# A change to a kernel

A Trainium2 kernel in raw Bass. Each change is traced through the code before it is run; then its result is given, and at the end why.

## The inputs

The reference program's inputs, by name, type and shape:

~~~text
x: float32 [6250, 128]
src: int32 [100000]
dst: int32 [100000]
edge_attr_128: float32 [100000, 128]
edge_attr_64: float32 [100000, 64]
L0_gnn_W: float32 [128, 128]
L0_gnn_att_src: float32 [128]
L0_gnn_att_dst: float32 [128]
L0_gnn_bias: float32 [128]
L0_gnn_We: float32 [64, 128]
L0_gnn_be: float32 [128]
L1_gnn_Wn: float32 [128, 128]
L1_gnn_We1: float32 [128, 128]
L1_gnn_be1: float32 [128]
L1_gnn_We2: float32 [128, 128]
L1_gnn_be2: float32 [128]
L1_gnn_W2: float32 [128, 128]
L1_gnn_b2: float32 [128]
L1_gnn_W3: float32 [128, 128]
L1_gnn_b3: float32 [128]
L2_gnn_W: float32 [128, 128]
L2_gnn_b: float32 [128]
L3_gnn_W1: float32 [128, 128]
L3_gnn_b1: float32 [128]
L3_gnn_W2: float32 [128, 128]
L3_gnn_b2: float32 [128]
~~~

## The kernel

This version passes the check below. Parts that the changes do not touch are left out, as marked.

~~~python
from contextlib import ExitStack
import concourse.bass as bass
from concourse import mybir
F32, BF16, I32, U32, U8 = mybir.dt.float32, mybir.dt.bfloat16, mybir.dt.int32, mybir.dt.uint32, mybir.dt.uint8
ALU = mybir.AluOpType
ACT = mybir.ActivationFunctionType
AX = mybir.AxisListType
P = 128
N, E, D = 6250, 100000, 128
NB = -(-N // P)
LAST = N - (NB - 1) * P
FULL = (NB - 1) * P
GRP = 4
STEPS = -(-(E // P + 1 + NB - 1) // GRP) * GRP
TICKS = STEPS // GRP
SG = -(-STEPS // P)
SW = SG * P
EW = STEPS * P
LOGN = 17
PLACES = 1 << LOGN
SF = PLACES // P
LOGF = SF.bit_length() - 1
LP = -(-E // SF)
LREST = E - (LP - 1) * SF
NO_NODE = 7000
SRC_BITS, EID_BITS = 13, 17
KEY_BASE = 0x40000000
KEY_MASK = KEY_BASE - 1
PAD_KEY = 0x7F000000
SIGN = 0x80000000
BIG = float(2 ** 100)
LOG2 = 0.6931471824645996
SLOPE = 0.2
EPS = 1e-5
RT = 14
GT = 4
GW = GT * GRP
RING = RT * GRP
SPAN = 4 * GW
ARENA_WORDS = 30056 + GRP * P + 8
BAD_SRC = 8000
FT = 6
MT = 4
LT = 4
HN = 4
ACT_BELOW = 29
CHUNKS = -(-E // P)
FTICKS = -(-CHUNKS // GRP)
EC = FTICKS * GRP * P
HT = 9
SETS = [list(range(b, min(b + GRP, NB))) for b in range(0, NB, GRP)]
NS = len(SETS)
PSETS = [list(range(q, q + GRP)) for q in range(0, 44, GRP)] + [[44, 45, 46], [47, 48]]
MOST_STEPS = (E + NB * (P - 1)) // P
READY = [STEPS if q[-1] >= NB - 2 else -(-MOST_STEPS * (q[-1] + 1) // (NB - 1) // GRP) * GRP for q in PSETS]
DUE = [n // GRP for n in READY]
AFTER = 18
assert len(PSETS) == NS and PSETS[-1][-1] == NB - 1 and max(READY) == STEPS
TRIOS = [list(range(b, min(b + 3, NB))) for b in range(0, NB, 3)]
PARTS = {4: (0, 12), 8: (12, 24), 12: (24, 36), 15: (36, 45), len(TRIOS): (45, NB + 1)}
class Count:
    def __init__(self, sem):
        self.sem, self.n = sem, 0
    def __call__(self, ins):
        ins.then_inc(self.sem, 1)
        self.n += 1
        return self.n
# ... lines 68 to 81 left out
PLAN = sort_plan()
def span(n):
    return SETS[n][0], SETS[n][-1] + 1
def width(n):
    return len(SETS[n]) * P
def pspan(n):
    return PSETS[n][0], PSETS[n][-1] + 1
def pwidth(n):
    return len(PSETS[n]) * P
def due(turn, lag):
    return [n for n in range(NS) if DUE[n] + lag == turn]
def run(generator):
    for _ in generator:
        pass
def weave(pieces, background, turns):
    live = list(pieces)
    left = list(turns)
    turn = 0
    while live or any(left):
        live = [g for g in live if next(g, "end") != "end"]
        turn += 1
        for k, gen in enumerate(background):
            if left[k] and (turn % 3 == 1 or not live):
                left[k] -= 1
                next(gen, None)
def background_turns(t):
    return (1, 1 + (t % 5 == 0))
def build_program(nc, A, out):
    with ExitStack() as ctx:
        def sb(name, shape, dt=F32):
            return ctx.enter_context(nc.sbuf_tensor(name, shape, dt))
        def dram(name, shape, dt=F32):
            return nc.dram_tensor(name, shape, dt, kind="Internal").ap()
        def sem(name):
            return ctx.enter_context(nc.semaphore(name))
        arena = sb("arena", [P, ARENA_WORDS])
        taken = [0]
        def part(shape, dt=F32):
            parts, free = shape[0], 1
            for n in shape[1:]:
                free *= n
            words = -(-free * {BF16: 2, U8: 1}.get(dt, 4) // 4)
            at = taken[0]
            taken[0] = at + words
            assert taken[0] <= ARENA_WORDS, taken[0]
            view = arena[0:parts, at:at + words].bitcast(dt)[:, 0:free]
            if len(shape) == 3:
                view = view.rearrange("p (a b) -> p a b", a=shape[1])
            return view
        bank = [ctx.enter_context(nc.psum_tensor(f"bank{i}", [P, 512], F32)) for i in range(8)]
# ... lines 132 to 145 left out
        x_sb = sb("x_sb", [P, NB, D])
        MATS = ("L0_gnn_W", "L1_gnn_Wn", "L1_gnn_We1", "L1_gnn_We2", "L1_gnn_W2", "L1_gnn_W3",
                "L2_gnn_W", "L3_gnn_W1", "L3_gnn_W2")
        ROWS = ("L0_gnn_att_src", "L0_gnn_att_dst", "L0_gnn_bias", "L1_gnn_be2", "L1_gnn_b3",
                "L2_gnn_b", "L3_gnn_b2")
        COLS = ("L1_gnn_be1", "L1_gnn_b2", "L3_gnn_b1")
        mats = {name: sb("w_" + name, [P, D]) for name in MATS}
        rows = {name: sb("r_" + name, [P, D]) for name in ROWS}
        cols = {name: sb("c_" + name, [P, 1]) for name in COLS}
        WEIGHTS_IN = 16 * (len(MATS) + len(ROWS) + len(COLS))
        acc = sb("acc", [P, NB + 1, D + 2])
# ... lines 157 to 181 left out
        inv_den = sb("inv_den", [P, NB])
# ... lines 183 to 245 left out
        res = [part([P, GRP, D]) for _ in range(4)]
        xb = [part([P, GRP, D]) for _ in range(2)]
# ... lines 248 to 250 left out
        xn = part([P, NB + 1, D])
# ... lines 252 to 296 left out
        f_hidden, f_log, f_plus, f_done, f_made = (
            sem("filter_" + n) for n in ("hidden", "log", "plus", "done", "made"))
        f_out = [sem(f"filter_out{k}") for k in range(2)]
        fold_made = sem("fold_made")
        l_in = [sem(f"places_in{k}") for k in range(2)]
        m_hot, m_spread, m_made = (sem("message_" + n) for n in ("hot", "spread", "made"))
        m_out = [sem(f"message_out{k}") for k in range(MT)]
        (hot_turned, masked, max_taken, dst_put, parts_split, hot_made, paired, pair_taken,
         edge_made, weight_made, scale_made, hot_weighted, product_done, summed) = (
            sem("gat_" + n) for n in ("hot_turned", "masked", "max_taken", "dst_put", "parts_split",
                                      "hot_made", "paired", "pair_taken", "edge_made", "weight_made",
                                      "scale_made", "hot_weighted", "product_done", "summed"))
        vec = sem("vector_own")
        degree_turned, degree_kept, degree_summed, degree_rooted = (
            sem("degree_" + n) for n in ("turned", "kept", "summed", "rooted"))
        fold_done, fold_taken, gcn_w_turned, gcn_w_kept = (
            sem(n) for n in ("fold_done", "fold_taken", "gcn_w_turned", "gcn_w_kept"))
        acc_zeroed = sem("acc_zeroed")
        n1_res, n1_x, n1_turned, n1_kept, n1_done, n1_rows = (
            sem("n1_" + n) for n in ("res", "x", "turned", "kept", "done", "rows"))
        (n2_turned, n2_kept, n2_first, n2_log, n2_plus, n2_second, n2_res, n2_taken, n2_x, n2_xturned,
         n2_xkept, n2_third, n2_rows) = (
            sem("n2_" + n) for n in ("turned", "kept", "first", "log", "plus", "second", "res", "taken",
                                     "x", "xturned", "xkept", "third", "rows"))
        table_out, shifted = sem("table_out"), sem("shifted")
        plain_hot, plain_product, plain_summed = sem("plain_hot"), sem("plain_product"), sem("plain_summed")
        n3_x, n3_acc = sem("n3_x"), sem("n3_acc")
        n4_turned, n4_kept, n4_first, n4_relu, n4_second, n4_res, n4_taken, n4_x = (
            sem("n4_" + n) for n in ("turned", "kept", "first", "relu", "second", "res", "taken", "x"))
        out_written = sem("out_written")
        IOTAS, CONSTANTS = 5, 3
        LAYERS = {"gat": 0, "cf": 1, "gcn": 2, "gin": 3}
        laps = [len(range(k, TICKS, RT)) for k in range(RT)]
        def slot(t, s=0):
            return (t % RT) * GRP + s
        def ring_value(layer, t):
            k = t % RT
            return 16 * GRP * (LAYERS[layer] * laps[k] + t // RT + 1)
        def spread_bank(n):
            return bank[(0, 1, 4, 5)[n % 4]]
        def f_value(n):
            k = n % FT
            return 16 * (len(range(k % 3, FTICKS if k < 3 else TICKS, 3)) + GRP * (n // FT + 1))
        def sum_place(t, s):
            if s == 0:
                return bank[6 + t % 2][:, 0:D + 1]
            return bank[4 + t % 2][:, (s - 1) * (D + 2):(s - 1) * (D + 2) + D + 1]
        pair_place = bank[6][:, 2 * P:2 * P + 6 * GW]
        def steps_before(at):
            return sum(2 if kind == "flip" else kind == "pair" for kind, _ in PLAN[:at])
        steps_of_v = {}
        def vector(e):
            own = Count(vec)
            own_unsorted = Count(sem("vector_unsorted"))
            def after(n):
                e.wait_ge(vec, n)
            def make_keys(hi, lo, lo_bits, own):
                t = own(e.memset(keys[0][:, :].bitcast(I32), PAD_KEY))
                k0 = keys[0][0:LP, :]
                e.wait_ge(index_loaded, 48)
                e.wait_ge(ahead_loaded, 96)
                e.wait_ge(own.sem, t)
                t = own(e.tensor_scalar(k0, hi[:, :], lo_bits, KEY_BASE, ALU.logical_shift_left, ALU.bitwise_or))
                e.wait_ge(own.sem, t)
                return own(e.tensor_tensor(k0, k0, lo, ALU.bitwise_or))
# ... lines 362 to 393 left out
            def clear_below(i):
                e.memset(below[i][:, 0:1], float(SF)).then_inc(below_cleared, 1)
# ... lines 396 to 514 left out
            for k in ("dst", "src"):
                e.memset(list_index[k][:, :].bitcast(I32), NO_NODE).then_inc(cleared, 1)
            e.memset(x_sb[:, NB - 1, :], 0.0).then_inc(cleared, 1)
            e.memset(ahead.bitcast(I32), NO_NODE).then_inc(cleared, 1)
            e.wait_ge(iotas, IOTAS)
# ... lines 520 to 634 left out
            for n in range(len(TRIOS) + 1):
# ... lines 636 to 641 left out
                if n:
# ... lines 643 to 647 left out
                    if b1 == NB:
                        after(q)
                        e.tensor_tensor(acc[:, NB - 1, D + 1:D + 2], acc[:, NB - 1, D + 1:D + 2], pad_col[:, :], ALU.add)
                    e.tensor_copy(dst_part[:, b0:b1], v[:, :, D + 1]).then_inc(table_put, 1)
            run(table_of_steps)
            e.wait_ge(table_put, len(TRIOS))
# ... lines 654 to 677 left out
            def block_registers(which, t):
                if t % 4 == 0:
                    e.load(block_regs, blk_int[which][:, t * GRP:t * GRP + 16])
            def block_sum(i, wid):
                b = e.snap(block_regs[i % 16], min_val=0, max_val=NB)
                return acc[:, bass.ds(b, 1), 0:wid].rearrange("p o d -> p (o d)")
            def gat_turn(t):
                e.wait_ge(local_row_in[t % 3], 16 * (t // 3 + 1))
                if t >= HT:
                    e.wait_ge(paired, (t - HT) // GT + 1)
                e.tensor_scalar(hot_t[t % HT][:, :], local_row[t % 3][:, :], iota_part[:, 0:1], None, ALU.is_equal
                                ).then_inc(hot_turned, 1)
                yield
            def gat_top(t):
                q = t % GT * GRP
                e.wait_ge(masked, t + 1)
                e.tensor_reduce(small["top"][:, t // GT % 2, q:q + GRP],
                                bank[2][:, :].rearrange("p (s n) -> p s n", s=GRP), AX.X, ALU.max
                                ).then_inc(max_taken, 1)
                yield
# ... lines 698 to 765 left out
            def gat_hot(t):
                i = t * GRP
                if t > 2:
                    e.wait_ge(product_done, t - 2)
                e.tensor_tensor(hot[t % 3][:, :, :], iota_free[:, :].unsqueeze(1).to_broadcast([P, GRP, P]),
                                local[0][:, i:i + GRP].unsqueeze(2).to_broadcast([P, GRP, P]),
                                ALU.is_equal).then_inc(hot_made, 1)
                yield
# ... lines 774 to 788 left out
            def f_plus_of(u):
                yield
                e.wait_ge(f_log, u + 1)
                e.scalar_tensor_tensor(magn[u % 2][:, :], bank[0][:, :], neg_col["L1_gnn_be1"][:, 0:1],
                                       magn[u % 2][:, :], ALU.max, ALU.add).then_inc(f_plus, 1)
                yield
# ... lines 795 to 818 left out
            def count_second():
                clear_below(1)
                yield
# ... lines 822 to 835 left out
            def gat_over():
                e.wait_ge(summed, STEPS)
                e.wait_ge(win_taken, 8)
                for k in range(2):
                    e.wait_ge(f_out[k], 16 * FTICKS // 2)
            def stats_of(n, mean):
                for k, b in enumerate(SETS[n]):
                    t = own(e.bn_stats(stats[:, b, :], res[n % 4][:, k, :]))
                after(t)
                for b in SETS[n]:
                    i = e.bn_aggr(moments[:, b, :], stats[:, b, :])
                i.then_inc(mean, 1)
            def shift_of(n, rs):
                b0, b1 = span(n)
                e.wait_ge(rs, n + 1)
                e.scalar_tensor_tensor(shift[:, b0:b1], moments[:, b0:b1, 0], -1.0, rstd[:, b0:b1], ALU.mult, ALU.mult
                                       ).then_inc(shifted, 1)
            def add_row(n, row):
                b0, b1 = span(n)
                return own(e.tensor_tensor(x_sb[:, b0:b1, :], x_sb[:, b0:b1, :],
                                           row[:, :].unsqueeze(1).to_broadcast([P, b1 - b0, D]), ALU.add))
            gat_over()
            t = own(e.tensor_scalar(inv_den[:, :], acc[:, 0:NB, D], 1e-16, None, ALU.add))
            after(t)
            own(e.reciprocal(inv_den[:, :], inv_den[:, :]))
            for t in range(NS + 3):
                n = t - 2
                if 0 <= n < NS:
                    shift_of(n, roots_made)
                n = t
                if n < NS:
                    b0, b1 = span(n)
                    q = own(e.tensor_tensor(xb[n % 2][:, 0:b1 - b0, :], x_sb[:, b0:b1, :],
                                            rows["L0_gnn_bias"][:, :].unsqueeze(1).to_broadcast([P, b1 - b0, D]),
                                            ALU.add))
                    after(q)
                    if n >= 4:
                        e.wait_ge(n1_x, n - 3)
                    for k, b in enumerate(SETS[n]):
                        i = e.scalar_tensor_tensor(res[n % 4][:, k, :], acc[:, b, 0:D], inv_den[:, b:b + 1],
                                                   xb[n % 2][:, k, :], ALU.mult, ALU.add)
                    i.then_inc(n1_res, 1)
                    e.wait_ge(n1_res, n + 1)
                    stats_of(n, means_made)
            def plain_sum(which, t, product, sums, base):
                block_registers(which, t)
                e.wait_ge(product, base // GRP + t + 1)
                for s in range(GRP):
                    i = t * GRP + s
                    if base + i:
                        e.wait_ge(sums, base + i)
                    a = block_sum(i, D)
                    e.tensor_tensor(a, a, bank[6 + t % 2][:, s * P:(s + 1) * P], ALU.add).then_inc(sums, 1)
                    yield
            order_regs = [e.register(f"order_reg{k}").__enter__() for k in range(GRP)]
            def blocks_of(which, n):
                q0, q1 = pspan(n)
                e.load(order_regs[0:q1 - q0], order_int[which][:, q0:q1])
                return [e.snap(r, min_val=0, max_val=NB - 1) for r in order_regs[0:q1 - q0]]
            def row_of(src, b):
                return src[:, bass.ds(b, 1), 0:D].rearrange("p o d -> p (o d)")
            def set_stats(n):
                for k, q in enumerate(PSETS[n]):
                    t = own(e.bn_stats(stats[:, q, :], res[n % 4][:, k, :]))
                after(t)
                for q in PSETS[n]:
                    i = e.bn_aggr(moments[:, q, :], stats[:, q, :])
                i.then_inc(means_made, 1)
            def set_shift(n, stage):
                q0, q1 = pspan(n)
                e.wait_ge(roots_made, stage * NS + n + 1)
                e.scalar_tensor_tensor(shift[:, q0:q1], moments[:, q0:q1, 0], -1.0, rstd[:, q0:q1], ALU.mult, ALU.mult
                                       ).then_inc(shifted, 1)
            def plain_layer(which, base, row, finish):
                added = None
                for t in range(TICKS + 3 + AFTER):
                    if 1 <= t <= NS:
                        added = add_row(t - 1, row)
                    if 0 <= t - 3 < TICKS:
                        run(plain_sum(which, t - 3, plain_product, plain_summed, base))
                    n = t - 1
                    if 0 <= n < TICKS:
                        i = n * GRP
                        if base // GRP + n > 1:
                            e.wait_ge(plain_product, base // GRP + n - 1)
                        e.tensor_tensor(hot[n % 2][:, :, :], iota_free[:, :].unsqueeze(1).to_broadcast([P, GRP, P]),
                                        local[which][:, i:i + GRP].unsqueeze(2).to_broadcast([P, GRP, P]),
                                        ALU.is_equal).then_inc(plain_hot, 1)
                    finish(t - 3, added)
# ... lines 925 to 981 left out
            for t in range(TICKS + 3):
                n = t - 3
                if n >= 0:
                    e.wait_ge(m_spread, n + 1)
                    e.wait_ge(f_in[n % FT], f_value(n))
                    if n >= MT:
                        e.wait_ge(m_out[n % MT], 16 * (n // MT))
                    e.tensor_tensor(message[n % MT][:, :, :], spread_bank(n)[:, :].rearrange("p (s d) -> p s d", s=GRP),
                                    filter_in[n % FT][:, :, :], ALU.mult).then_inc(m_made, 1)
                n = t
                if n < TICKS:
# ... lines 993 to 1006 left out
            e.tensor_copy(deg_t[:, 4:SG, :], bank[1][:, 0:(SG - 4) * P].rearrange("p (g n) -> p g n", n=P)
                          ).then_inc(degree_kept, 1)
            e.wait_ge(acc_zeroed, NS + 1)
            plain_layer(1, 0, half_row, finish_second)
            e.wait_ge(n2_rows, NS)
            e.wait_ge(n2_x, 2 * NS)
            e.wait_ge(table_out, 16 * NB)
            plain_layer(0, STEPS, rows["L2_gnn_b"], finish_third)
            e.wait_ge(n3_acc, NS)
            e.wait_ge(table_out, 2 * 16 * NB)
            plain_layer(0, 2 * STEPS, rows["L3_gnn_b2"], finish_fourth)
        def scalar(e):
            own = Count(sem("scalar_own"))
            def count_below(i, index, last):
                e.wait_ge(index_loaded, 48)
                if i:
                    e.wait_ge(ahead_loaded, 96)
                e.wait_ge(off_bias_made, 1)
                e.wait_ge(below_cleared, i + 1)
                for b in range(1, last + 1):
                    if i * ACT_BELOW + b > 1:
                        e.wait_ge(counted, i * ACT_BELOW + b - 1)
                    e.activation(sign_junk[:, :], index[:, :], ACT.Sign, bias=off_bias[0:LP, b:b + 1],
                                 accum_out=below[i][:, b:b + 1]).then_inc(counted, 1)
                    yield
# ... lines 1032 to 1089 left out
            e.dma_start(x_sb[:, 0:NB - 1, :], A["x"][0:FULL, :].rearrange("(b p) d -> p b d", p=P)
                        ).then_inc(x_loaded, 16)
            e.dma_start(x_sb[0:LAST, NB - 1, :], A["x"][FULL:N, :]).then_inc(x_loaded, 16)
            run(count_below(0, list_index["dst"], ACT_BELOW))
            e.wait_ge(gcn_w_turned, 1)
# ... lines 1095 to 1116 left out
            def gat_dst(g):
                i, c = g * GW, g * GW % SPAN
                if g >= SPAN // GW:
                    e.wait_ge(paired, g - SPAN // GW + 1)
                e.copy(parts[:, 0, 0, c + 1:c + 1 + GW], a_dst[:, i:i + GW]).then_inc(dst_put, 1)
            def gat_weight(g):
                r = g % 2
                weight, edge2 = small["weight"][:, r, :], small["edge2"][:, r, :]
                e.wait_ge(edge_made, g + 1)
                q = own(e.activation(edge2, edge2, ACT.Relu, scale=-1.0))
                e.wait_ge(own.sem, q)
                e.activation(weight, edge2, ACT.Exp, scale=-1.0).then_inc(weight_made, 1)
                if g >= 2:
                    e.wait_ge(summed, (g - 1) * GW)
                e.activation(small["scale"][:, r, :], small["drop"][:, r, :], ACT.Exp).then_inc(scale_made, 1)
            def gat_weigh(t):
                weight = small["weight"][:, t // GT % 2, t % GT * GRP:(t % GT + 1) * GRP]
                e.wait_ge(weight_made, t // GT + 1)
                e.wait_ge(hot_made, t + 1)
                for s in range(GRP):
                    ins = e.activation(hot[t % 3][:, s, :], hot[t % 3][:, s, :], ACT.Copy, scale=weight[:, s:s + 1])
                ins.then_inc(hot_weighted, 1)
            def second_list():
                for _ in range(4):
                    yield
                yield from sort_keys(1)
            def softplus(n, wid, m, bk, col, done, free, log_made):
                e.wait_ge(done, n + 1)
                if n > 1:
                    e.wait_ge(free, n - 1)
                q = own(e.activation(m[n % 2][:, 0:wid], bk[:, 0:wid], ACT.Abs, bias=cols[col][:, 0:1]))
                e.wait_ge(own.sem, q)
                q = own(e.activation(m[n % 2][:, 0:wid], m[n % 2][:, 0:wid], ACT.Exp, scale=-1.0))
                e.wait_ge(own.sem, q)
                e.activation(m[n % 2][:, 0:wid], m[n % 2][:, 0:wid], ACT.Ln, bias=1.0).then_inc(log_made, 1)
            def f_made_of(u):
                e.wait_ge(f_done, u + 1)
                if u > 1:
                    e.wait_ge(f_out[u % 2], 16 * (u // 2))
                e.copy(filters[u % 2][:, :, :], bank[1][:, :].rearrange("p (s d) -> p s d", s=GRP)).then_inc(f_made, 1)
            def f_soft(u):
                softplus(u, GRP * P, magn, bank[0], "L1_gnn_be1", f_hidden, f_done, f_log)
# ... lines 1159 to 1172 left out
            def root(n, mean, rs):
                b0, b1 = span(n)
                e.wait_ge(mean, n + 1)
                q = own(e.activation(rstd[:, b0:b1], moments[:, b0:b1, 1], ACT.Ln, bias=eps_col[:, 0:1]))
                e.wait_ge(own.sem, q)
                e.activation(rstd[:, b0:b1], rstd[:, b0:b1], ACT.Exp, scale=-0.5).then_inc(rs, 1)
            def first_normed(n):
                e.wait_ge(shifted, n + 1)
                for k, b in enumerate(SETS[n]):
                    ins = e.activation(x_sb[:, b, :], res[n % 4][:, k, :], ACT.Identity, scale=rstd[:, b:b + 1],
                                       bias=shift[:, b:b + 1])
                ins.then_inc(n1_x, 1)
            def keep(n, buf, bk, turned, used, kept):
                e.wait_ge(turned, n + 1)
                if n > 1:
                    e.wait_ge(used, n - 1)
                e.copy(buf[n % 2][:, 0:width(n)], bk[:, 0:width(n)]).then_inc(kept, 1)
            for t in range(NS + 9):
                n = t - 8
                if 0 <= n < NS:
                    b0, b1 = span(n)
                    e.wait_ge(n1_done, n + 1)
                    e.copy(xn[:, b0:b1, :],
                           bank[6 + n % 2][:, 0:width(n)].rearrange("p (b d) -> p b d", d=D)).then_inc(n1_rows, 1)
                n = t - 6
                if 0 <= n < NS:
                    keep(n, xt, bank[4 + n % 2], n1_turned, n1_done, n1_kept)
                n = t - 3
                if 0 <= n < NS:
                    first_normed(n)
                n = t - 1
                if 0 <= n < NS:
                    root(n, means_made, roots_made)
            e.wait_ge(start_in, 80)
            starts = [e.register(f"start_reg_a{k}").__enter__() for k in range(16)]
            for n in range(TICKS):
                if n >= FT:
                    e.wait_ge(m_made, n - FT + 1)
                if n % 4 == 0:
                    e.load(starts, start_row[:, n * GRP:n * GRP + 16])
                for s in range(GRP // 2, GRP):
                    at = e.snap(starts[(n * GRP + s) % 16], min_val=0, max_val=2 * EW - P)
                    e.dma_start(filter_in[n % FT][:, s, :], filter_table[bass.ds(at, P), :]
                                ).then_inc(f_in[n % FT], 16)
            e.wait_ge(degree_summed, 1)
            q = own(e.activation(inv_sqrt_deg[:, :], bank[2][:, 0:NB], ACT.Ln, bias=1.0))
            e.wait_ge(own.sem, q)
            e.activation(inv_sqrt_deg[:, :], inv_sqrt_deg[:, :], ACT.Exp, scale=-0.5).then_inc(degree_rooted, 1)
            order_regs = [e.register(f"order_reg_a{k}").__enter__() for k in range(GRP)]
            def set_root(n, stage):
                q0, q1 = pspan(n)
                e.wait_ge(means_made, stage * NS + n + 1)
                q = own(e.activation(rstd[:, q0:q1], moments[:, q0:q1, 1], ACT.Ln, bias=eps_col[:, 0:1]))
                e.wait_ge(own.sem, q)
                e.activation(rstd[:, q0:q1], rstd[:, q0:q1], ACT.Exp, scale=-0.5).then_inc(roots_made, 1)
            def blocks_of(which, n):
                q0, q1 = pspan(n)
                e.load(order_regs[0:q1 - q0], order_int[which][:, q0:q1])
                return [e.snap(r, min_val=0, max_val=NB - 1) for r in order_regs[0:q1 - q0]]
            def row_of(src, b):
                return src[:, bass.ds(b, 1), 0:D].rearrange("p o d -> p (o d)")
            def set_taken(n, which, base, free, taken):
                blocks = blocks_of(which, n)
                e.wait_ge(plain_summed, base + READY[n])
                if n >= 4:
                    e.wait_ge(*free)
                for k, b in enumerate(blocks):
                    ins = e.copy(res[n % 4][:, k, :], row_of(acc, b))
                ins.then_inc(taken, 1)
            def normed(n, k, to):
                q = PSETS[n][k]
                return e.activation(to, res[n % 4][:, k, :], ACT.Identity, scale=rstd[:, q:q + 1], bias=shift[:, q:q + 1])
            def set_keep(n, buf, bk, turned, used, kept):
                e.wait_ge(turned, n + 1)
                if n > 1:
                    e.wait_ge(used, n - 1)
                e.copy(buf[n % 2][:, 0:pwidth(n)], bk[:, 0:pwidth(n)]).then_inc(kept, 1)
            for t in range(TICKS + AFTER):
                for n in due(t, 8):
                    set_keep(n, third_buf, bank[5], n2_xturned, n2_third, n2_xkept)
                for n in due(t, 6):
                    e.wait_ge(shifted, NS + n + 1)
                    if n > 1:
                        e.wait_ge(n2_xturned, n - 1)
# ... lines 1257 to 1270 left out
            for t in range(TICKS + AFTER):
                for n in due(t, 2):
                    blocks = blocks_of(0, n)
                    e.wait_ge(shifted, 2 * NS + n + 1)
                    for k, b in enumerate(blocks):
                        ins = normed(n, k, row_of(x_sb, b))
# ... lines 1277 to 1282 left out
            for t in range(TICKS + AFTER):
                for n in due(t, 5):
                    blocks = blocks_of(0, n)
                    e.wait_ge(shifted, 3 * NS + n + 1)
                    for k, b in enumerate(blocks):
                        ins = normed(n, k, row_of(x_sb, b))
# ... lines 1289 to 1302 left out
        def tensor(e):
# ... lines 1304 to 1415 left out
            def gat_mask(t):
                e.wait_ge(hot_turned, t + 1)
                bk = bank[2]
                if t:
                    e.wait_ge(max_taken, t)
                e.wait_ge(ring[t % RT], ring_value("gat", t))
                for s in range(GRP):
                    e.matmul(bk[:, s * P:(s + 1) * P], gathered[:, slot(t, s), D + 1:D + 2].to_broadcast([P, P]),
                             ident[:, :], start=(s == 0), stop=False, is_transpose=True)
                e.matmul(bk[:, :], far[:, :], hot_t[t % HT][:, :], start=False, stop=True).then_inc(masked, 1)
            def gat_pair(g):
                e.wait_ge(parts_split, g + 1)
                if g:
                    e.wait_ge(pair_taken, g)
                if g > 1:
                    e.wait_ge(summed, (g * GT - 6) * GRP + 1)
                for j in range(GW):
                    t, s, c = g * GT + j // GRP, j % GRP, (g * GW + j) % SPAN + 1
                    o = pair_place[:, 6 * j:6 * j + 6].rearrange("p (k a) -> p k a", a=2)
                    ins = e.matmul(o, hot_t[t % HT][:, s * P:(s + 1) * P], upper[:, :, :, c], start=True, stop=True)
                ins.then_inc(paired, 1)
            def gat_product(t):
                e.wait_ge(hot_weighted, t + 1)
                if t > 1:
                    e.wait_ge(summed, (t - 1) * GRP)
                if t % GT == 2:
                    e.wait_ge(pair_taken, min(t // GT + 2, TICKS // GT))
                for s in range(GRP):
                    ins = e.matmul(sum_place(t, s), hot[t % 3][:, s, :], gathered[:, slot(t, s), 0:D + 1],
                                   start=True, stop=True)
                ins.then_inc(product_done, 1)
            def f_filter(u):
                e.wait_ge(f_plus, u + 1)
                if u:
                    e.wait_ge(f_made, u)
                for s in range(GRP):
                    e.matmul(bank[1][:, s * P:(s + 1) * P], ones_b[:, :], bias_parts[:, :], start=True, stop=False)
                    ins = e.matmul(bank[1][:, s * P:(s + 1) * P], magn[u % 2][:, s * P:(s + 1) * P],
                                   mats["L1_gnn_We2"][:, :], start=False, stop=True)
                ins.then_inc(f_done, 1)
            def f_hidden_of(u):
                e.wait_ge(edge_in[u % 3], 16 * (u // 3 + 1))
                if u:
                    e.wait_ge(f_plus, u)
                e.matmul(bank[0][:, :], mats["L1_gnn_We1"][:, :], edge_t[u % 3][:, :], start=True, stop=True
                         ).then_inc(f_hidden, 1)
            def second_list():
                for _ in range(4):
                    yield
                yield from sort_keys(1)
                yield
                yield from step_table(1)
# ... lines 1468 to 1479 left out
            e.wait_ge(win_taken, 8)
            def turn(n, bk, src, kept, lag, turned):
                if n >= lag:
                    e.wait_ge(kept, n - lag + 1)
                for k, b in enumerate(SETS[n]):
                    ins = e.transpose(bk[:, k * P:(k + 1) * P], src[:, b, 0:D], ident[:, :])
                ins.then_inc(turned, 1)
            def times(n, bk, buf, mat, done):
                for k in range(len(SETS[n])):
                    ins = e.matmul(bk[:, k * P:(k + 1) * P], buf[n % 2][:, k * P:(k + 1) * P], mat[:, :],
                                   start=True, stop=True)
                ins.then_inc(done, 1)
            for t in range(NS + 8):
                n = t - 7
                if 0 <= n < NS:
                    e.wait_ge(n1_kept, n + 1)
                    if n > 1:
                        e.wait_ge(n1_rows, n - 1)
                    times(n, bank[6 + n % 2], xt, mats["L1_gnn_Wn"], n1_done)
                n = t - 5
                if 0 <= n < NS:
                    e.wait_ge(n1_x, n + 1)
                    turn(n, bank[4 + n % 2], x_sb, n1_kept, 2, n1_turned)
            e.wait_ge(n1_rows, NS)
            e.wait_ge(acc_zeroed, NS + 1)
            blocks = [e.register(f"block_reg_t{k}").__enter__() for k in range(16)]
            for n in range(TICKS):
                if n % 4 == 0:
                    e.load(blocks, blk_int[0][:, n * GRP:n * GRP + 16])
                e.wait_ge(m_hot, n + 1)
                if n > 3:
                    e.wait_ge(m_made, n - 3)
                for s in range(GRP):
                    b = e.snap(blocks[(n * GRP + s) % 16], min_val=0, max_val=NB)
                    ins = e.matmul(spread_bank(n)[:, s * P:(s + 1) * P], hot_n[n % HN][:, s * P:(s + 1) * P],
                                   xn[:, bass.ds(b, 1), :].rearrange("p o d -> p (o d)"), start=True, stop=True)
                ins.then_inc(m_spread, 1)
            def set_turn(n, bk, src, turned):
                for k in range(len(PSETS[n])):
                    ins = e.transpose(bk[:, k * P:(k + 1) * P], src[:, k, :], ident[:, :])
                ins.then_inc(turned, 1)
            def set_times(n, bk, buf, mat, done):
                for k in range(len(PSETS[n])):
                    ins = e.matmul(bk[:, k * P:(k + 1) * P], buf[n % 2][:, k * P:(k + 1) * P], mat[:, :],
                                   start=True, stop=True)
                ins.then_inc(done, 1)
            def finish_second(t):
                for n in due(t, 9):
# ... lines 1528 to 1567 left out
            def no_finish(t):
                pass
            def plain_layer(layer, base, finish):
                for n in range(TICKS + AFTER):
                    finish(n)
                    if n >= TICKS:
                        continue
                    e.wait_ge(plain_hot, base + n + 1)
                    e.wait_ge(ring[n % RT], ring_value(layer, n))
                    if base + n > 1:
                        e.wait_ge(plain_summed, (base + n - 1) * GRP)
                    for s in range(GRP):
                        ins = e.matmul(bank[6 + n % 2][:, s * P:(s + 1) * P], hot[n % 2][:, s, :],
                                       gathered[:, slot(n, s), 0:D], start=True, stop=True)
                    ins.then_inc(plain_product, 1)
            e.wait_ge(m_hot, TICKS)
            e.wait_ge(m_made, TICKS)
            for g in range(SG):
                ins = e.transpose(bank[g // 4][:, (g % 4) * P:(g % 4 + 1) * P], degree_part[:, g * P:(g + 1) * P],
# ... lines 1587 to 1595 left out
        def gpsimd(e):
            def gather(dst, table, index, done):
                e.indirect_dma_start(out=dst, out_offset=None, in_=table,
                                     in_offset=bass.IndirectOffsetOnAxis(ap=index, axis=0)).then_inc(done, 16)
            def windows(i):
                e.wait_ge(starts_made, (1, 3)[i])
                e.wait_ge(list_out, 16 * (i + 1))
                for g in range(SG):
                    gather(window[:, g * P:(g + 1) * P], sorted_keys[i].rearrange("(n o) -> n o", o=1),
                           start_u[:, g:g + 1], windows_in)
# ... lines 1606 to 1612 left out
            def second_list():
                for _ in range(4):
                    yield
                for kind, _ in PLAN:
                    if kind == "flip":
                        yield
                    yield
                yield
                for _ in range(12):
                    yield
                windows(1)
            e.wait_ge(gat_table_out, 16 * len(PARTS))
            e.wait_ge(win_taken, 4)
            background = [iter(()), second_list()]
            for t in range(TICKS):
                weave([], background, background_turns(t))
                if t >= RT:
                    e.wait_ge(product_done, t - RT + 1)
                for s in range(GRP):
                    i = t * GRP + s
                    gather(gathered[:, slot(t, s), :], gat_table, pick[0][:, i:i + 1], ring[t % RT])
            for g in background:
                run(g)
            for n in range(NS):
                b0, b1 = span(n)
                e.wait_ge(n1_res, n + 1)
                e.memset(acc[:, b0:b1, 0:D], 0.0).then_inc(acc_zeroed, 1)
            e.memset(xn[:, NB, :], 0.0).then_inc(acc_zeroed, 1)
            def plain_layer(table, which, base):
                for t in range(TICKS):
                    if t >= RT:
                        e.wait_ge(plain_product, base + t - RT + 1)
                    for s in range(GRP):
                        i = t * GRP + s
                        gather(gathered[:, slot(t, s), 0:D], table, pick[which][:, i:i + 1], ring[t % RT])
            e.wait_ge(local_out, 16)
            flat_local = local_rows.rearrange("(o s) -> o s", o=1)
            messages = message_table.rearrange("(p f) d -> p f d", p=P)
            def places_in(b):
                if b > 1:
                    e.wait_ge(m_hot, (b - 1) * LT)
                e.dma_start(local_in[b % 2][:, :],
                            flat_local[:, b * LT * GRP * P:(b + 1) * LT * GRP * P].to_broadcast([P, LT * GRP * P])
                            ).then_inc(l_in[b % 2], 16)
            places_in(0)
            places_in(1)
            for k in range(2):
                e.wait_ge(f_out[k], 16 * FTICKS // 2)
            e.wait_ge(start_in, 80)
            e.wait_ge(summed, STEPS)
            e.wait_ge(win_taken, 8)
            for t in range(TICKS + 4):
                if t % LT == 1 and 1 < t // LT + 1 < TICKS // LT:
                    places_in(t // LT + 1)
                n = t - 4
                if n >= 0:
                    e.wait_ge(m_made, n + 1)
                    e.dma_start(messages[:, n * GRP:(n + 1) * GRP, :], message[n % MT][:, :, :]
                                ).then_inc(m_out[n % MT], 16)
            for k in range(MT):
                e.wait_ge(m_out[k], 16 * len(range(k, TICKS, MT)))
            plain_layer(message_table, 1, 0)
            e.wait_ge(plain_summed, STEPS)
            e.wait_ge(table_out, 16 * NB)
            plain_layer(node_table[0], 0, TICKS)
            e.wait_ge(plain_summed, 2 * STEPS)
            e.wait_ge(table_out, 2 * 16 * NB)
            plain_layer(node_table[1], 0, 2 * TICKS)
        def sync(e):
            MAIN = LP // 16 * 16
            def row_in(tile, flat, done):
                e.dma_start(tile[0:MAIN, :], flat[0:MAIN * SF].rearrange("(p f) -> p f", f=SF)).then_inc(done, 16)
                e.dma_start(tile[MAIN:LP - 1, :], flat[MAIN * SF:(LP - 1) * SF].rearrange("(p f) -> p f", f=SF)
                            ).then_inc(done, 16)
                last = flat.shape[0] - (LP - 1) * SF
                e.dma_start(tile[LP - 1:LP, 0:last], flat[(LP - 1) * SF:].rearrange("(p f) -> p f", p=1)
                            ).then_inc(done, 16)
            e.wait_ge(cleared, 1)
            row_in(list_index["dst"][:, :].bitcast(I32), A["dst"], index_loaded)
# ... lines 1692 to 1710 left out
            def edges_in(u):
                if u > 2:
                    e.wait_ge(f_hidden, u - 2)
                e.dma_start(edge_t[u % 3][:, :], A["edge_cols"][:, u * GRP * P:(u + 1) * GRP * P]
                            ).then_inc(edge_in[u % 3], 16)
            def places_in(t):
                if t >= 3:
                    e.wait_ge(hot_turned, t - 2)
                e.dma_start(local_row[t % 3][:, :],
                            flat_local[:, t * GRP * P:(t + 1) * GRP * P].to_broadcast([P, GRP * P])
                            ).then_inc(local_row_in[t % 3], 16)
            def filters_out(u):
                e.wait_ge(f_made, u + 1)
                e.dma_start(filter_table[u * GRP * P:(u + 1) * GRP * P, :].rearrange("(s p) d -> p s d", p=P),
                            filters[u % 2][:, :, :]).then_inc(f_out[u % 2], 16)
# ... lines 1726 to 1744 left out
            for k in range(2):
                at = k * EW + (CHUNKS * P if k else EC)
                n = ((k + 1) * EW - at) // P
                e.dma_start(filter_table[at:(k + 1) * EW, :].rearrange("(s p) d -> p s d", p=P),
                            zero_row[:, :].unsqueeze(1).to_broadcast([P, n, D])).then_inc(start_in, 16)
            e.wait_ge(local_out, 16)
            background = [iter(()), second_list()]
            for t in range(TICKS + 6):
                weave([], background, background_turns(t))
                if t < TICKS:
                    places_in(t)
                if 0 <= t - 1 < FTICKS:
                    edges_in(t - 1)
                if 0 <= t - 6 < FTICKS:
                    filters_out(t - 6)
            for g in background:
                run(g)
            for k in range(2):
                e.wait_ge(f_out[k], 16 * FTICKS // 2)
            e.wait_ge(start_in, 80)
            e.wait_ge(local_out, 16)
            e.wait_ge(summed, STEPS)
            e.wait_ge(win_taken, 8)
            starts = [e.register(f"start_reg{k}").__enter__() for k in range(16)]
            for n in range(TICKS):
                if n >= FT:
                    e.wait_ge(m_made, n - FT + 1)
                if n % 4 == 0:
                    e.load(starts, start_row[:, n * GRP:n * GRP + 16])
                for s in range(GRP // 2):
                    at = e.snap(starts[(n * GRP + s) % 16], min_val=0, max_val=2 * EW - P)
                    e.dma_start(filter_in[n % FT][:, s, :], filter_table[bass.ds(at, P), :]
                                ).then_inc(f_in[n % FT], 16)
            order_regs = [e.register(f"order_reg_s{k}").__enter__() for k in range(GRP)]
            tables = [t.rearrange("(b p) d -> b p d", p=P) for t in node_table]
            results = out[0:FULL, :].rearrange("(b p) d -> b p d", p=P)
            def blocks_out(n, which, to, src, done):
                q0, q1 = pspan(n)
                e.load(order_regs[0:q1 - q0], order_int[which][:, q0:q1])
                for k in range(q1 - q0):
                    if to is results and q0 + k == NB - 1:
                        e.dma_start(out[FULL:N, :], src[0:LAST, NB - 1, 0:D]).then_inc(done, 16)
                        continue
                    b = e.snap(order_regs[k], min_val=0, max_val=NB - 1 - (to is results))
                    e.dma_start(to[bass.ds(b, 1), :, :].rearrange("o p d -> (o p) d"),
                                src[:, bass.ds(b, 1), 0:D].rearrange("p o d -> p (o d)")).then_inc(done, 16)
            for n in range(NS):
                e.wait_ge(n2_rows, n + 1)
                blocks_out(n, 1, tables[0], acc, table_out)
            for n in range(NS):
                e.wait_ge(n3_x, n + 1)
                blocks_out(n, 0, tables[1], x_sb, table_out)
            for n in range(NS):
                e.wait_ge(n4_x, n + 1)
                blocks_out(n, 0, results, x_sb, out_written)
            e.wait_ge(out_written, 16 * NB)
        block = ctx.enter_context(nc.Block())
# ... lines 1802 to 1806 left out
INPUTS = ["x", "src", "dst", "edge_attr_128", "L0_gnn_W", "L0_gnn_att_src", "L0_gnn_att_dst", "L0_gnn_bias",
          "L1_gnn_Wn", "L1_gnn_We1", "L1_gnn_be1", "L1_gnn_We2", "L1_gnn_be2", "L1_gnn_W2", "L1_gnn_b2",
          "L1_gnn_W3", "L1_gnn_b3", "L2_gnn_W", "L2_gnn_b", "L3_gnn_W1", "L3_gnn_b1", "L3_gnn_W2", "L3_gnn_b2"]
def kernel(**inputs):
# ... lines 1811 to 1817 left out
    for name in INPUTS + ["edge_cols"]:
        arrays[name] = edge_cols if name == "edge_cols" else np.ascontiguousarray(inputs[name])
        args[name] = nc.dram_tensor(name, arrays[name].shape, mybir.dt.from_np(arrays[name].dtype),
                                    kind="ExternalInput").ap()
    out = nc.dram_tensor("out", (N, D), F32, kind="ExternalOutput").ap()
# ... lines 1823 to 1825 left out
~~~

## The check

Each version is built for the chip and then run in the instruction-level simulator with its race detector on. The run must end, and the outputs must be finite and agree with the reference within bounds. A version can fail by a data race, a semaphore race, a deadlock, NaN or inf, wrong values, a read of memory that it has not written, or a refusal by the build. The simulator fills memory that was never written with NaN and refuses most reads of bytes that still belong to an earlier tile. The race detector takes semaphore waits and drains, with what follows from them, as order. Queue order serves between TensorE's matmuls and transposes, except in the row-tile case below; on another engine it does not order a compute instruction's write after an earlier compute instruction's read, whatever the distance. It also counts as data races, when nothing orders them, two engines on one PSUM bank and 32-partition quadrant, reads included; two matmuls from different row tiles of one tiling mode into one bank and quadrant; and two Pool instructions in which different Q7 cores both read or both write the same 16 partitions, the cores being counted from each operand's start partition. A wait on an engine's compute instruction covers its earlier compute instructions. Most reads of SBUF or PSUM bytes last written under another tensor's name are refused, padding included.

## Change 1, to the kernel above

~~~diff
--- before.py
+++ after.py
@@ -312,8 +312,8 @@
         fold_done, fold_taken, gcn_w_turned, gcn_w_kept = (
             sem(n) for n in ("fold_done", "fold_taken", "gcn_w_turned", "gcn_w_kept"))
         acc_zeroed = sem("acc_zeroed")
-        n1_res, n1_x, n1_turned, n1_kept, n1_done, n1_rows = (
-            sem("n1_" + n) for n in ("res", "x", "turned", "kept", "done", "rows"))
+        n1_biased, n1_res, n1_x, n1_turned, n1_kept, n1_done, n1_rows = (
+            sem("n1_" + n) for n in ("biased", "res", "x", "turned", "kept", "done", "rows"))
         (n2_turned, n2_kept, n2_first, n2_log, n2_plus, n2_second, n2_res, n2_taken, n2_x, n2_xturned,
          n2_xkept, n2_third, n2_rows) = (
             sem("n2_" + n) for n in ("turned", "kept", "first", "log", "plus", "second", "res", "taken",
@@ -864,16 +864,12 @@
                     shift_of(n, roots_made)
                 n = t
                 if n < NS:
-                    b0, b1 = span(n)
-                    q = own(e.tensor_tensor(xb[n % 2][:, 0:b1 - b0, :], x_sb[:, b0:b1, :],
-                                            rows["L0_gnn_bias"][:, :].unsqueeze(1).to_broadcast([P, b1 - b0, D]),
-                                            ALU.add))
-                    after(q)
+                    e.wait_ge(n1_biased, n + 1)
                     if n >= 4:
                         e.wait_ge(n1_x, n - 3)
                     for k, b in enumerate(SETS[n]):
                         i = e.scalar_tensor_tensor(res[n % 4][:, k, :], acc[:, b, 0:D], inv_den[:, b:b + 1],
-                                                   xb[n % 2][:, k, :], ALU.mult, ALU.add)
+                                                   x_sb[:, b, :], ALU.mult, ALU.add)
                     i.then_inc(n1_res, 1)
                     e.wait_ge(n1_res, n + 1)
                     stats_of(n, means_made)
@@ -1501,7 +1497,7 @@
                     e.wait_ge(n1_x, n + 1)
                     turn(n, bank[4 + n % 2], x_sb, n1_kept, 2, n1_turned)
             e.wait_ge(n1_rows, NS)
-            e.wait_ge(acc_zeroed, NS + 1)
+            e.wait_ge(acc_zeroed, 1)
             blocks = [e.register(f"block_reg_t{k}").__enter__() for k in range(16)]
             for n in range(TICKS):
                 if n % 4 == 0:
@@ -1635,9 +1631,9 @@
                 run(g)
             for n in range(NS):
                 b0, b1 = span(n)
-                e.wait_ge(n1_res, n + 1)
-                e.memset(acc[:, b0:b1, 0:D], 0.0).then_inc(acc_zeroed, 1)
-            e.memset(xn[:, NB, :], 0.0).then_inc(acc_zeroed, 1)
+                e.tensor_tensor(x_sb[:, b0:b1, :], x_sb[:, b0:b1, :],
+                                rows["L0_gnn_bias"][:, :].unsqueeze(1).to_broadcast([P, b1 - b0, D]), ALU.add
+                                ).then_inc(n1_biased, 1)
             def plain_layer(table, which, base):
                 for t in range(TICKS):
                     if t >= RT:
@@ -1654,13 +1650,18 @@
                 e.dma_start(local_in[b % 2][:, :],
                             flat_local[:, b * LT * GRP * P:(b + 1) * LT * GRP * P].to_broadcast([P, LT * GRP * P])
                             ).then_inc(l_in[b % 2], 16)
-            places_in(0)
-            places_in(1)
             for k in range(2):
                 e.wait_ge(f_out[k], 16 * FTICKS // 2)
             e.wait_ge(start_in, 80)
             e.wait_ge(summed, STEPS)
             e.wait_ge(win_taken, 8)
+            places_in(0)
+            places_in(1)
+            e.memset(xn[:, NB, :], 0.0).then_inc(acc_zeroed, 1)
+            for n in range(NS):
+                b0, b1 = span(n)
+                e.wait_ge(n1_res, n + 1)
+                e.memset(acc[:, b0:b1, 0:D], 0.0).then_inc(acc_zeroed, 1)
             for t in range(TICKS + 4):
                 if t % LT == 1 and 1 < t // LT + 1 < TICKS // LT:
                     places_in(t // LT + 1)
~~~

### Trace

1. The hunks in order.
 - Semaphores: `n1_biased` is added.
 - Vector, after the GAT layer: the add of `L0_gnn_bias` into `xb[n % 2]` and its `after(q)` go; a wait `n1_biased >= n + 1` comes in; the third tensor of `scalar_tensor_tensor` is now `x_sb[:, b, :]`.
 - Tensor: `acc_zeroed, NS + 1` before the message matmuls becomes `acc_zeroed, 1`.
 - Gpsimd, first loop: the memsets of `acc` and `xn` become an in-place add of the bias row on `x_sb[:, b0:b1, :]`, incrementing `n1_biased`.
 - Gpsimd, later: `places_in(0)`, `places_in(1)` move below the waits on `f_out`, `start_in`, `summed`, `win_taken`; then the `xn` memset, then the `acc` memsets.

2. Constants. NB = ceil(6250/128) = 49, NS = 13 (twelve sets of four, one of one). E//P = 781; 781+1+48 = 830, rounded up to 832 = STEPS, TICKS = 208.

3. In-place add on Pool: operands are `x_sb` [P,4,128] F32 in SBUF, a broadcast of `rows["L0_gnn_bias"]` in SBUF, output `x_sb`. Pool may not touch PSUM; none here is PSUM. Output equals the first input element for element. Start partitions are all 0, so each core works on its own 16 partitions. Legal.

4. Who else touches `x_sb` before the add? It is loaded by two scalar DMAs on `x_loaded`, and its last block is memset by Vector (`cleared`). Readers of the raw x are the table-building transposes of TensorE, in lines left out or in the `TRIOS` loop. Does Pool order itself behind them? Its preceding waits are `gat_table_out >= 16 * len(PARTS)`, `win_taken >= 4`, and per tick from RT on `product_done`. The `gat_table_out` DMAs write the GAT table, which holds a product of x for every block, so their completion follows the products, hence the transposes reading x, hence the load. PARTS's last key is `len(TRIOS)`, covering blocks 45 to 49. That ordering rests on the table being made from `x_sb`; the lines are partly left out, but the chain is the natural one. The last tick also waits `product_done >= 208 - 14 = 194`, a PE instruction far past the table build, and a wait on it covers PE's earlier instructions.

5. Does anything read x later than the table as raw x? In the printed code the reads are the removed bias add, `scalar_tensor_tensor`, `turn(..., x_sb, ...)` of the normed rows, and `add_row` in the plain layers, after `first_normed` rewrote it. So none sees the biased value wrongly.

6. `rows["L0_gnn_bias"]` is loaded by DMA under WEIGHTS_IN. Vector formerly read it. Does Pool have a wait that covers the load? The matrices and rows share one semaphore of 16*(9+7+3) = 304 by name, so a full wait covers all of them. The GAT table needs `L0_gnn_W` and the attention rows; `gat_table_out` follows instructions that had to wait for that full count, since a partial count of a semaphore shared by DMAs in flight together names no particular DMA. The waiting line is not printed, but the count constant shows a whole-group wait. Pool is then ordered transitively.

7. Vector: set n=0 waits `n1_biased >= 1`, reads `x_sb[:, 0:4]`, `acc`, `inv_den`. The removed `after(q)` had another use: `inv_den` is written by `own(e.reciprocal(inv_den...))` with no `after` on it. The code before was

`after(t)`
`own(e.reciprocal(inv_den[:, :], inv_den[:, :]))`

and the first loop turn's `q = own(e.tensor_tensor(xb...))` followed by `after(q)` waited for a later Vector instruction's count on `vec`, covering the reciprocal. Now, for t=0: `n = t - 2 = -2`, no `shift_of`; `n = 0`, wait `n1_biased >= 1` (increment by Pool), no `n1_x` wait; then `scalar_tensor_tensor(res[0][:,0,:], acc[:,0,0:D], inv_den[:, 0:1], x_sb...)`.

8. Does any wait between the reciprocal and that read cover the reciprocal? `n1_biased` is incremented by Pool's add. Pool's instructions before it wait for `product_done`, `win_taken`, `gat_table_out`, none of them after Vector's reciprocal. `product_done >= 194` precedes the end of the GAT layer, while the reciprocal follows `gat_over`, which waits `summed >= 832`. So no path leads from the reciprocal's completion to the wait. Could `Count` wait by itself? Its `__call__` only does `ins.then_inc(self.sem, 1)` and counts.

9. Is queue order enough on Vector for this read after write? The Trainium skill's VectorE page states that the DRAIN does not make a same-engine read-after-write safe: a [P,1] operand used as the next op's per-partition scalar is measured stale without a semaphore. Here `inv_den[:, 0:1]` is exactly that form, and the reciprocal is the directly preceding Vector instruction. The check takes only waits and drains as order on engines other than TensorE. The read of `inv_den` is therefore unordered with its write, on every schedule.

10. Other items, briefly. WAR on `res[n % 4]`: `n1_x >= n - 3` stays. `first_normed` writes `x_sb` in block b after `shifted`, which follows `n1_res`, so it follows the read. Vector's former read of `xb` has no remaining use there.

11. `acc_zeroed`: TensorE waits 1; the first increment is now the `xn` memset, so block 49 of `xn` is zeroed before the first message matmul; `n1_rows >= NS` covers blocks 0 to 48. All increments come from Pool in program order. Could a different increment meet the wait of 1? The `acc` memsets also increment, but a later Pool instruction of the same queue; a wait on an engine's compute instruction covers its earlier compute instructions. Vector's `acc_zeroed >= NS + 1 = 14` before `plain_layer` still counts 13+1.

12. Deadlock: Pool now blocks on `n1_res` after its `summed` wait. Vector's `n1_res` needs `n1_biased`, issued before Pool's waits, and `n1_x` from Scalar. The message loop on Vector starts after its 16 normalisation turns, needing `l_in`, issued by then. Pool waits `f_out`, `start_in`, `win_taken`, which Vector also passes in `gat_over` except `start_in`, which comes from DMAs. No cycle. `places_in(0)` and `(1)` move behind the waits on `f_out`, `start_in`, `summed` and `win_taken` but ahead of those on `n1_res`, and hold no wait themselves.

13. Weighing. The reciprocal's write of `inv_den` against the first `scalar_tensor_tensor`'s read of it has lost its only wait, with no transitive substitute. It is met at t=0 on every run. The remaining hunks close on the printed lines, with step 4 and step 6 leaning on lines left out. The forecast is a data race on `inv_den`.

Verdict before the run: it fails with a data race (chance of passing: 4 in 100).

### Result

The version failed with a data race.

~~~text
RaceCondition: Single-core race (core 0)
READ(inv_den) without proper synchronization with prior op WRITE(inv_den) which is DVE instruction #2950, but this READ is only synchronized with DVE instructions through #2949.
Prior Instruction I-13841 : DVE Reciprocal wait:S[vector_own]>=691 out=[dt.float32@inv_den_set:[[49, 128], [1, 49]]] in=[dt.float32@inv_den_set:[[49, 128], [1, 49]]]  update:S[vector_own]++1
Current Instruction I-13843 : DVE TensorScalarPtr wait:S[n1_biased]>=1 out=[dt.float32@arena_set:[[30576, 128], [1, 128]]] in=[dt.float32@acc_set:[[6500, 128], [1, 128]], dt.float32@inv_den_set:[[49, 128], [1, 1]], dt.float32@x_sb_set:[[6272, 128], [1, 128]]] op0=AluOpType.mult reverse0=False op1=AluOpType.add reverse1=False apply_transpose=False is_tensor_scalar_addr=False is_scalar_tensor_tensor=True is_tensor_tensor_scan=False negate_second_output=False 
~~~

## Trying a fix

Steps 7 to 9 name this fault: instruction #2950 is the `reciprocal`, the read I-13843 waits only on `n1_biased`, and its order reaches #2949. A Vector wait counting the reciprocal, once before the loop, serves every set; no other printed read lost its wait.

~~~diff
--- before.py
+++ after.py
@@ -858,5 +858,5 @@
             t = own(e.tensor_scalar(inv_den[:, :], acc[:, 0:NB, D], 1e-16, None, ALU.add))
             after(t)
-            own(e.reciprocal(inv_den[:, :], inv_den[:, :]))
+            after(own(e.reciprocal(inv_den[:, :], inv_den[:, :])))
             for t in range(NS + 3):
                 n = t - 2
~~~

`own` returns the count of the reciprocal, so the new wait orders its write before every read of `inv_den`. No increment is added and the wait needs only an earlier Vector instruction, so no count shifts and no cycle forms. The risk is a later fault the first one hid: the Pool adds on other blocks of `x_sb`, the moved `places_in` calls, or arena space likely shared in left-out lines. The existing waits appear to cover these. Chance of passing: 87 in 100.

The patched version passed the check.

The pass confirms that the missing wait on the reciprocal was the fault. The patch cures it and keeps the change; it gives up no overlap that the data allowed, since the first `scalar_tensor_tensor` needs that result. The forecast's "every read of `inv_den`" is too wide: the in-place reciprocal reads it too, behind `after(t)`. No run tested the other hunks alone, and the patched version was not run on a chip.

## Why change 1 failed

In the kernel before the change, `after(q)` waited on a later `vec` increment than the reciprocal's, so it covered that write too. The Trainium skill's VectorE page gives the rule: the DRAIN does not make a same-engine read-after-write safe. It measured a [P,1] `tensor_reduce` result as stale; whether a chip would read this 49-column reciprocal stale is not known. A stale read would take the denominator in place of its inverse.

The trace in hindsight. The forecast before the first run was right. Step 8 decided it, after step 7 found that `after(q)` had also covered the reciprocal; step 9 supplied the rule.

Two lists are short. Steps 4 and 8 leave out Pool's waits on `starts_made` and `list_out`, which it has reached in `windows(0)` and `windows(1)` before the add; the message shows that they do not cover the reciprocal. Step 5 says "In the printed code the reads are the removed bias add, `scalar_tensor_tensor`, `turn(..., x_sb, ...)`" and `add_row`. The sync queue's `blocks_out` also reads `x_sb`, for `tables[1]` and `results`. Both come after `n3_x` and `n4_x`, so the conclusion holds.

The recounted numbers agree: 832 steps, 208 ticks, 13 sets, 304, 194, 16 turns, 14.

Steps 4 and 6 rested on left-out lines, and so did step 12's `l_in`. The patched version passed with those hunks in place, so the check found no Pool race or deadlock there.

To carry over. When a Vector instruction and its completion wait are removed, list the earlier reads and writes which the wait also covered. A Vector read of what an earlier Vector instruction wrote, a scalar operand included, needs a wait or a drain between the two that covers the write; a wait on a later compute instruction of the engine serves as well, as `after(q)` did.
